# A change to a kernel

A Trainium2 kernel in raw Bass. Each change is traced through the code before it is run; then its result is given, and at the end why.

## The inputs

From the reference program:

~~~python
kernel_name = 'mk_adaln_d1_jaxref_r4_ac8eb7'
~~~

The reference program's inputs, by name, type and shape:

~~~text
L0_attn_input_tensor: float32 [8, 1024, 256]
L0_attn_Wx: float32 [512, 256]
L0_attn_Wz: float32 [512, 256]
L0_attn_conv_w: float32 [512, 1, 4]
L0_attn_conv_b: float32 [512]
L0_attn_Wb: float32 [512, 512]
L0_attn_Wc: float32 [512, 512]
L0_attn_Wdt: float32 [8, 512]
L0_attn_b_dt: float32 [8]
L0_attn_log_a: float32 [8]
L0_attn_d_param: float32 [8]
L0_attn_gn_w: float32 [512]
L0_attn_gn_b: float32 [512]
L0_attn_Wout: float32 [256, 512]
L0_ffn_attention_mask: float32 [4, 1, 1024, 1024]
L0_ffn_position_ids: int32 [4, 1024]
L0_ffn_router_w: float32 [256, 1]
L0_ffn_router_b: float32 [1]
L0_ffn_wq: float32 [256, 256]
L0_ffn_wk: float32 [256, 256]
L0_ffn_wv: float32 [256, 256]
L0_ffn_wo: float32 [256, 256]
L0_ffn_w1: float32 [256, 1024]
L0_ffn_w2: float32 [1024, 256]
L0_ffn_ln1: float32 [256]
L0_ffn_ln2: float32 [256]
L0_c: float32 [8, 256]
L0_wmod: float32 [256, 1536]
~~~

## The kernel

This version passes the check below. Parts that the changes do not touch are left out, as marked.

~~~python
from contextlib import ExitStack
import concourse.bass as bass
from concourse import mybir
from concourse.alu_op_type import AluOpType as ALU
F32 = mybir.dt.float32
BF16 = mybir.dt.bfloat16
I32 = mybir.dt.int32
U32 = mybir.dt.uint32
ACT = mybir.ActivationFunctionType
AX = mybir.AxisListType
P = 128
NB, L, D = 8, 1024, 256
MB = 4
INNER, HEADS, STATE, TAPS = 512, 8, 64, 4
T = L // P
KD, KC = D // P, INNER // P
HALF = L // 2
NG = 4
ROWS = 3 * NG
FH, HD, F = 16, 16, 1024
KSEL = L // 8
NSEL = KSEL - 1
# ... lines 23 to 27 left out
ROUND = 12582912.0
TWO_PI = (6.28125, 0.0019352436065673828, 6.35732715934e-08)
# ... lines 30 to 36 stand in the diff
def later(b):
    return not isinstance(b, int) or b > 0
class Chain:
    def __init__(self, sem, name):
        self.sem, self.name, self.k = sem, name, 0
    def __call__(self, eng, b, ins):
        ins.then_inc(self.sem, 1)
        self.k += 1
        eng.wait_ge(self.sem, at(self.sem, b, self.k))
    def end(self):
        assert self.k == CHAINS[self.name], (self.name, self.k)
        self.k = 0
class Ring:
    def __init__(self, banks, filled, drained):
        self.banks, self.filled, self.drained = banks, filled, drained
    def bank(self, q):
        return self.banks[q % 4]
    def full(self, b, q):
        return self.filled[q % 4], at(self.filled[q % 4], b, q // 4 + 1)
    def read(self, b, q):
        return self.drained[q % 4], at(self.drained[q % 4], b, q // 4 + 1)
def adaln_block(nc, x, wxT, wzT, wbT, wcT, wdtT, woT, cols, bdt, loga, mask, pos, rw, rb,
                wqkv, wo, w1, w2, lncols, cT, wmod, out):
    ctx = ExitStack()
    with ctx:
        def sb(name, shape, dt=F32):
            return ctx.enter_context(nc.sbuf_tensor(name, shape, dt))
        def chunk(c):
            return slice((c % 4) * P, (c % 4) * P + P)
        def sig(name, per=1):
            sem = ctx.enter_context(nc.semaphore(name))
            PER_BATCH[id(sem)] = per
            return sem
        mod_d = nc.dram_tensor("mod_scratch", (NB, 6 * D), F32, kind="Internal").ap()
        x1_d = nc.dram_tensor("x1_scratch", (L, D), F32, kind="Internal").ap()
        wx_s = sb("wx_s", [P, KD, INNER])
# ... lines 73 to 106 left out
        mc = sb("mc", [P, 4])
        modrow = sb("modrow", [P, 4, D])
        xr = sb("xr", [P, T, D])
        hT = sb("hT", [P, KD, L])
# ... lines 111 to 114 left out
        CT = sb("CT", [P, 2, KC, HALF])
        EC = sb("EC", [P, KC * L])
# ... lines 117 to 156 left out
        den = sb("den", [P, FH])
# ... lines 158 to 167 left out
        h2 = EC[:, 0:T * D].rearrange("p (t n) -> p t n", t=T)
        wog_s = CT[:, 0, 0:2, :].rearrange("p a n -> p (a n)").rearrange("p (k n) -> p k n", k=KC)
        rwc, cg, sg = CT[:, 1, 0, 0:D], CT[:, 1, 0, D:2 * D], CT[:, 1, 1, 0:D]
# ... lines 171 to 182 left out
        scr = EC[:, 0:2048].rearrange("p (h n) -> p h n", h=FH)
        AT = EC[:, 2048:4096].rearrange("p (h n) -> p h n", h=FH)
# ... lines 185 to 190 left out
        Pm = Mt[:, 0, :].rearrange("p (t n) -> p t n", t=T)
        mrows = Mt[:, 1, :]
# ... lines 193 to 201 stand in the diff
        junkd = Mt[:, 0, 0:2 * D].rearrange("p (a n) -> p a n", a=2)
        mcin_s = sb("mcin_s", [P, KD, NB])
        mcin = mcin_s[:, :, :]
        wmod_s = xT[:, 0:3, :].rearrange("p k n -> p (k n)")[:, 0:KD * 6 * D].rearrange("p (k n) -> p k n", k=KD)
        mod8 = CT[0:NB, 1, :, :].rearrange("p a n -> p (a n)")[:, 0:6 * D]
        sgn8, abs8 = EC[0:NB, L:L + D], EC[0:NB, L + D:L + 2 * D]
        ps = [ctx.enter_context(nc.psum_tensor(f"ps{i}", [P, 512], F32)) for i in range(8)]
# ... lines 209 to 263 left out
        hn2_ready = sig("hn2_ready", T)
        w_ready = sig("w_ready", T)
        rows2_ready = sig("folded_rows_ready")
        c0_ready = sig("router_constant_ready")
        gd_ready = sig("gated_by_dve_ready", 4)
# ... lines 269 to 275 stand in the diff
        xs_loaded = sig("xs_gathered", 16)
        m_loaded = sig("mask_gathered", 16)
# ... lines 278 to 282 left out
        fs2_ready = sig("ffn_rms2_ready")
        frr2_ready = sig("ffn_rms2_inv")
# ... lines 285 to 290 stand in the diff
        mx_ready = sig("max_ready", 4)
        prob_ready = sig("prob_ready", FH)
        hnb_ready = sig("ffn_hn2_ready")
        so_ready = sig("proc_ready")
        scattered = sig("scattered", 16)
        def ring(name, banks, jobs):
# ... lines 297 to 308 stand in the diff
        first_loads = ((bdt_s[:, :], bdt), (arow[:, :], loga.partition_broadcast(P)), (cols_s[:, :, :], cols), (wx_s[:, :, :], kp(wxT)),
# ... lines 310 to 316 left out
        def _(sp):
            sp.dma_start(mcin, cT.rearrange("(k p) n -> p k n", p=P)).then_inc(mload, 16)
            sp.dma_start(wmod_s[:, :, 0:2 * D], kp(wmod)[:, :, 0:2 * D]).then_inc(mload, 16)
            sp.dma_start(xin[:, :, :], x[0, :, :].rearrange("(t p) n -> p t n", p=P)).then_inc(x_loaded, 16)
            sp.dma_start(wmod_s[:, :, 2 * D:], kp(wmod)[:, :, 2 * D:]).then_inc(mload2, 16)
            for dst, src in first_loads:
                sp.dma_start(dst, src).then_inc(wload, 16)
            for dst, src in mixer_loads:
                sp.dma_start(dst, src).then_inc(wload2, 16)
            for dst, src in ffn_loads:
                sp.dma_start(dst, src).then_inc(fload, 16)
# ... lines 328 to 330 left out
            def loads(b):
                if later(b):
                    sp.wait_ge(so_ready, at(so_ready, b - 1, 1))
                if later(b):
                    sp.wait_ge(scattered, at(scattered, b - 1, 16))
# ... lines 336 to 340 left out
            def prefetch(b):
                sp.wait_ge(sc_filled, at(sc_filled, b, 8))
                sp.wait_ge(bt_filled, at(bt_filled, b, 4))
                sp.dma_start(xin[:, :, :], x[bass.ds(b + 1, 1), :, :].rearrange("a (t p) n -> p (a t) n", p=P)
                             ).then_inc(x_loaded, 16)
            def stores(b):
                for j in range(4):
                    rows = slice(2 * j, 2 * j + 2)
                    sp.wait_ge(x1_ready, at(x1_ready, b, j + 1))
                    sp.dma_start(x1_d[2 * j * P:2 * (j + 1) * P, :].rearrange("(t p) n -> p t n", p=P),
                                 xr[:, rows, :]).then_inc(x1_stored, 16)
                for j in range(4):
# ... lines 353 to 359 stand in the diff
            for b in range(1, NB - 1):
                loads(b)
                prefetch(b)
                stores(b)
# ... lines 364 to 370 stand in the diff
            g = nc.gpsimd
# ... lines 372 to 376 left out
            def ln_in(b, half):
                q, o = slice(4 * half, 4 * half + 4), 3 * half
                pool.wait_ge(var_ready, at(var_ready, b, half + 1))
                g.tensor_tensor(rstd[:, q], rstd[:, q], mhalf[:, q], ALU.pow).then_inc(rstd_ready, 1)
                pool.wait_ge(rstd_ready, at(rstd_ready, b, o + 1))
                g.tensor_tensor(mrs[:, q], mv[:, q, 0], rstd[:, q], ALU.mult).then_inc(rstd_ready, 1)
                pool.wait_ge(rstd_ready, at(rstd_ready, b, o + 2))
                g.tensor_tensor(mrs[:, q], mrs[:, q], negone[:, q], ALU.mult).then_inc(rstd_ready, 1)
            link(g.memset(ident[:, :], 0.0))
            link(g.affine_select(out=ident[:, :], in_=ident[:, :], compare_op=ALU.not_equal, fill=1.0,
                                 base=0, pattern=[[-1, P]], channel_multiplier=1))
# ... lines 388 to 391 left out
            link(g.affine_select(out=tri[:, :], in_=tri[:, :], compare_op=ALU.is_gt, fill=0.0,
                                 base=0, pattern=[[1, P]], channel_multiplier=-1))
            link(g.memset(causal[:, :, :], 0.0))
            link(g.affine_select(out=causal[:, :, :], in_=causal[:, :, :], compare_op=ALU.is_ge, fill=MASKED,
                                 base=0, pattern=[[0, 4], [1, P]], channel_multiplier=-1))
# ... lines 397 to 409 left out
            link(g.affine_select(out=upto[:, :], in_=upto[:, :], compare_op=ALU.is_ge, fill=0.0,
                                 base=0, pattern=[[1, P]], channel_multiplier=-1))
# ... lines 412 to 464 left out
            def fold_rows(b):
# ... lines 466 to 468 left out
                g.tensor_tensor(sg, modrow[:, 1, :], modrow[:, 3, :], ALU.mult).then_inc(rows2_ready, 1)
            def out_(b):
# ... lines 471 to 473 left out
                for half in range(2):
                    for k in range(2):
                        s = slice(half * HALF, (half + 1) * HALF)
                        pool.wait_ge(yn_ready, at(yn_ready, b, half * KC + k + 1))
                        g.tensor_tensor(xT[:, k, s], xT[:, k, s], zs[:, k, s], ALU.mult).then_inc(g_ready, 1)
                for j in range(4):
# ... lines 480 to 493 stand in the diff
                pool.wait_ge(gidx_ready, at(gidx_ready, b, 1))
                pool.wait_ge(x1_stored, at(x1_stored, b, 64))
                take_waits()
                g.indirect_dma_start(xs, None, x1_d[:, :], bass.IndirectOffsetOnAxis(ap=xidx[:, 0:1], axis=0)
                                     ).then_inc(xs_loaded, 16)
                g.indirect_dma_start(mrows, None, mask, bass.IndirectOffsetOnAxis(ap=midx[:, 0:1], axis=0)
                                     ).then_inc(m_loaded, 16)
# ... lines 501 to 526 stand in the diff
                carry_columns(b, 0, range(KC))
# ... lines 528 to 538 left out
        def _(act):
# ... lines 540 to 543 left out
            a.activation(mod8[:, 0:2 * D], ps[4][0:NB, :], ACT.Copy).then_inc(setup_act, 1)
# ... lines 545 to 547 left out
            for j in (1, 2):
                act.wait_ge(setup_pe, j + 2)
                a.activation(mod8[:, 2 * j * D:2 * (j + 1) * D], ps[4 + j][0:NB, :], ACT.Copy).then_inc(setup_act, 1)
            def ln_apply(b, half):
                act.wait_ge(rstd_ready, at(rstd_ready, b, 3 * half + 3))
# ... lines 553 to 568 stand in the diff
                    for k in range(KC):
                        s = xT[:, k, half * HALF:(half + 1) * HALF]
                        a.activation(s, s, ACT.Identity, bias=gab[:, 3, k:k + 1], scale=gab[:, 2, k:k + 1]
                                     ).then_inc(yn_ready, 1)
            def second_norm(b):
                for j in range(4):
                    act.wait_ge(mrsb_ready, at(mrsb_ready, b, j + 1))
                    for t in (2 * j, 2 * j + 1):
                        a.activation(h2[:, t, :], xr[:, t, :], ACT.Identity, bias=mrsb[:, t:t + 1],
                                     scale=rstdb[:, t:t + 1]).then_inc(hn2_ready, 1)
# ... lines 579 to 585 stand in the diff
                        ins = a.activation(xcv[:, m, o:o + HALF], bank[:, :], ACT.Copy)
                        ins.then_inc(proj.drained[q % 4], 1)
            def last_tap(b, half):
# ... lines 589 to 595 stand in the diff
            def x_silu(b, half, pair):
                for m in (2 * pair, 2 * pair + 1):
                    s = xT[:, m, half * HALF:(half + 1) * HALF]
                    act.wait_ge(conv_ready, at(conv_ready, b, half * KC + m + 1))
                    a.activation(s, s, ACT.Silu).then_inc(xT_ready, 1)
            def z_silu(b, half, pair):
                for m in (2 * pair, 2 * pair + 1):
                    q = J_Z + half * KC + m
                    act.wait_ge(*proj.full(b, q))
                    a.activation(zs[:, m, half * HALF:(half + 1) * HALF], proj.bank(q)[:, :], ACT.Silu
                                 ).then_inc(proj.drained[q % 4], 1)
            def softplus(b):
                a.preload_act_table_set("natural_log_exp_and_others")
                act.wait_ge(u_ready, at(u_ready, b, 1))
                a.activation(ue, ue, ACT.Exp, scale=-1.0).then_inc(l_ready, 1)
                act.wait_ge(l_ready, at(l_ready, b, 1))
                a.activation(ul, ue, ACT.Ln, bias=1.0).then_inc(l_ready, 1)
# ... lines 613 to 636 left out
            def scan(b, last):
# ... lines 638 to 644 left out
                def tokens(c):
# ... lines 646 to 651 left out
                    a.activation(XB[:, c % 2, 0, :], ps[6][:, :], ACT.Copy).then_inc(Xd_ready, 1)
                decay(0)
                tokens(0)
                for c in range(1, T):
                    tokens(c)
# ... lines 657 to 662 stand in the diff
                    act.wait_ge(*ffn.full(b, F_WROW + j))
                    bank = ffn.bank(F_WROW + j)
                    ins = a.activation(wrow[:, j * HALF:(j + 1) * HALF], bank[:, :], ACT.Copy)
                    ins.then_inc(ffn.drained[(F_WROW + j) % 4], 1)
            def ffn_hnT(b):
                act.wait_ge(*ffn.full(b, F_HNT))
                bank = ffn.bank(F_HNT)
                ins = a.activation(hnT_, bank[:, 0:D], ACT.Copy)
                ins.then_inc(ffn.drained[F_HNT % 4], 1)
# ... lines 672 to 678 stand in the diff
                a.activation(sc_[:, :, :], ang[:, :, :], ACT.Sin).then_inc(sin_ready, 1)
            def ffn_qT(b):
                for j, dst in ((F_QT, qT), (F_KT, kT)):
                    act.wait_ge(*ffn.full(b, j))
                    bank = ffn.bank(j)
                    ins = a.activation(dst.rearrange("p m n -> p (m n)"), bank[:, :], ACT.Copy)
                    ins.then_inc(ffn.drained[j % 4], 1)
            def ffn_softmax(b):
                for h in range(FH):
                    if h % 4 == 0:
                        act.wait_ge(mx_ready, at(mx_ready, b, h // 4 + 1))
                    a.activation(scr[:, h, 0:NSEL], scr[:, h, 0:NSEL], ACT.Exp, bias=mx[:, h:h + 1],
                                 accum_out=den[:, h:h + 1]).then_inc(prob_ready, 1)
            def ffn_AT(b):
                for j in range(4):
                    act.wait_ge(*ffn.full(b, F_AT + j))
                    bank = ffn.bank(F_AT + j)
                    ins = a.activation(AT[0:NSEL, 4 * j:4 * j + 4, :].rearrange("p t n -> p (t n)"),
# ... lines 697 to 706 stand in the diff
                ins = a.activation(hnT_, bank[:, 0:D], ACT.Copy)
                ins.then_inc(ffn.drained[F_HNBT % 4], 1)
            def ffn_gelu(b):
                for j in range(2):
                    act.wait_ge(*ffn.full(b, F_W1 + j))
                    bank = ffn.bank(F_W1 + j)
                    ins = a.activation(gT[:, 4 * j:4 * j + 4, :].rearrange("p t n -> p (t n)"), bank[:, :],
# ... lines 714 to 721 stand in the diff
                if f is None:
# ... lines 723 to 768 left out
                    ffn_gelu(f)
# ... lines 770 to 775 stand in the diff
            batch(0, None)
            for b in range(1, NB - 1):
                batch(b, b - 1)
            batch(NB - 1, NB - 2, last=True)
# ... lines 780 to 793 left out
        def _(dve):
# ... lines 795 to 802 left out
            def ln_stats(b, tiles):
                dve.wait_ge(x_loaded, at(x_loaded, b, 16))
                for t in tiles:
                    ins = v.bn_stats(st6[:, t, :], xin[:, t, :])
                    if t % 4 == 3:
# ... lines 808 to 814 stand in the diff
                q = slice(4 * half, 4 * half + 4)
# ... lines 816 to 850 left out
            def conv(b, half, m2):
                pair = (2 * m2, 2 * m2 + 1)
                for tap in range(TAPS - 1):
                    for m in pair:
# ... lines 855 to 861 left out
                        elif m == pair[1]:
                            chV(dve, b, ins)
            def conv_first_half(b):
# ... lines 865 to 871 stand in the diff
            def dt_rows(b):
                dve.wait_ge(*proj.full(b, J_DT))
                v.tensor_scalar(uq, proj.bank(J_DT)[:, 0:256], bdt_s[:, :], None, ALU.add
                                ).then_inc(proj.drained[J_DT % 4], 1)
            def dt_cols(b):
                dve.wait_ge(*proj.full(b, J_UT))
                src = proj.bank(J_UT)[:, 0:256].rearrange("p (t q r) -> p q t r", t=2, q=4)[:, :, :, 0:HEADS]
                v.tensor_copy(ut.rearrange("p (q t h) -> p q t h", q=4, t=2), src
                              ).then_inc(proj.drained[J_UT % 4], 1)
                dve.wait_ge(*proj.read(b, J_UT))
                v.scalar_tensor_tensor(ue, ut, -1.0, ut, ALU.mult, ALU.max).then_inc(u_ready, 1)
            def decay_steps(b):
                dve.wait_ge(l_ready, at(l_ready, b, 2))
                chD(dve, b, v.scalar_tensor_tensor(dtt, ut, 0.0, ul, ALU.max, ALU.add))
                v.tensor_tensor(da.rearrange("p (c h) -> p c h", c=T), dtt.rearrange("p (c h) -> p c h", c=T),
                                arow[:, :].unsqueeze(1).broadcast_to([P, T, HEADS]), ALU.mult).then_inc(da_ready, 1)
# ... lines 888 to 1069 left out
            def ffn_onehot(b):
                dve.wait_ge(G_ready, at(G_ready, b, T))
                chR(dve, b, v.tensor_tensor(rank[:, :], later_[:, :], above[:, :], ALU.subtract))
                dve.wait_ge(*ffn.full(b, F_RANK))
                v.tensor_tensor(rank[:, :], rank[:, :], ffn.bank(F_RANK)[:, 0:T], ALU.add
                                ).then_inc(ffn.drained[F_RANK % 4], 1)
                dve.wait_ge(*ffn.read(b, F_RANK))
# ... lines 1077 to 1079 left out
            def ffn_pick(b):
                v.tensor_scalar(moff[:, :], boff[:, :], float((MB - 1) * L), None, ALU.min)
                dve.wait_ge(*ffn.full(b, F_IDX))
                bank = ffn.bank(F_IDX)
                ins = v.tensor_copy(self_[:, 0:1], bank[:, 0:1])
                ins.then_inc(ffn.drained[F_IDX % 4], 1)
                dve.wait_ge(*ffn.read(b, F_IDX))
                v.tensor_copy(xidx[:, :], self_[:, 0:1])
                v.tensor_scalar(gidx[:, :], self_[:, 0:1], boff[:, :], None, ALU.add)
# ... lines 1089 to 1094 stand in the diff
                take_waits()
                chR(dve, b, v.bn_aggr(sm[:, 8:10], st1[:, :]))
# ... lines 1097 to 1110 left out
                v.tensor_scalar(hn, hs, sm[:, 3:4], None, ALU.mult).then_inc(hn_ready, 1)
# ... lines 1112 to 1132 left out
            def ffn_rope(b):
# ... lines 1134 to 1136 left out
                ins.then_inc(ffn.drained[F_QK % 4], 1)
                dve.wait_ge(*ffn.read(b, F_QK))
# ... lines 1139 to 1148 left out
                v.tensor_tensor(qkr[:, :, :, 0:HD].rearrange("p s h n -> p (s h) n"),
                                qk.rearrange("p (h n) -> p h n", n=HD),
                                rt.rearrange("p (h n) -> p h n", n=HD), ALU.add).then_inc(rope_ready, 1)
                dve.wait_ge(*ffn.full(b, F_MSEL))
# ... lines 1153 to 1162 stand in the diff
                                           ALU.mult, ALU.add).then_inc(ffn.drained[q % 4], 1)
# ... lines 1164 to 1180 stand in the diff
                bank = ffn.bank(q)
                ins = v.tensor_tensor(x1s, hs, bank[:, 0:D], ALU.add)
                ins.then_inc(ffn.drained[q % 4], 1)
# ... lines 1184 to 1188 left out
                v.tensor_scalar(hn, x1s, sm[:, 5:6], None, ALU.mult).then_inc(hnb_ready, 1)
            def ffn_end(b):
                q = F_W2
                dve.wait_ge(*ffn.full(b, q))
                bank = ffn.bank(q)
                ins = v.tensor_tensor(x1s, x1s, bank[:, 0:D], ALU.add)
                ins.then_inc(ffn.drained[q % 4], 1)
# ... lines 1196 to 1199 left out
                v.tensor_tensor(x1s, x1s, xs, ALU.add).then_inc(so_ready, 1)
                chR.end()
            def batch(b, f, last=False):
# ... lines 1203 to 1209 left out
                    ffn_onehot(f)
                conv(b, 1, 1)
# ... lines 1212 to 1219 stand in the diff
                if f is not None:
# ... lines 1221 to 1230 stand in the diff
                    ffn_x1(f)
                    ffn_end(f)
# ... lines 1233 to 1238 left out
            batch(NB - 1, NB - 2, last=True)
            f = NB - 1
            out_(f)
# ... lines 1242 to 1252 stand in the diff
        def _(pe):
            t_ = nc.tensor
            def modulation(j):
                for k in range(KD):
# ... lines 1257 to 1270 left out
            def ln_in(b, half):
                if later(b):
                    if half == 0:
                        pe.wait_ge(Eg_ready, at(Eg_ready, b - 1, 2 * T))
                    else:
# ... lines 1276 to 1282 stand in the diff
                    ins.then_inc(proj.filled[q % 4], 1)
            def project(b, q, w, m, rhs, nk, half, first=False):
                if q >= 4:
                    pe.wait_ge(*proj.read(b, q - 4))
                bank = proj.bank(q)
                for k in range(nk):
                    if first and k % 2 == 0:
                        pe.wait_ge(xT_ready, at(xT_ready, b, 4 * half + k + 2))
                    ins = t_.matmul(bank[:, :], w[:, k, m * P:(m + 1) * P],
# ... lines 1292 to 1300 stand in the diff
            def dt_proj(b):
                pe.wait_ge(xT_ready, at(xT_ready, b, 8))
                pe.wait_ge(*proj.read(b, J_DT - 4))
# ... lines 1304 to 1307 left out
                ins.then_inc(proj.filled[J_DT % 4], 1)
            def dt_cols(b):
                pe.wait_ge(*proj.read(b, J_UT - 4))
                pe.wait_ge(*proj.read(b, J_DT))
                for i in range(2):
                    ins = t_.transpose(proj.bank(J_UT)[:, i * P:(i + 1) * P], uq[:, i * P:(i + 1) * P], ident[:, :])
                ins.then_inc(proj.filled[J_UT % 4], 1)
            def decay_sums(b):
                pe.wait_ge(*proj.read(b, J_CUM - 4))
# ... lines 1317 to 1321 left out
            def bc_proj(b, half, ms):
                for m in ms:
                    project(b, J_BC[half][m], wb_s if m < KC else wc_s, m % KC, xT, KC, half, first=m == 0)
# ... lines 1325 to 1460 left out
            def ffn_turn(b, q, src):
                if q >= 4:
                    pe.wait_ge(*ffn.read(b, q - 4))
                bank = ffn.bank(q)
                for k in range(KD):
                    ins = t_.transpose(bank[:, k * P:(k + 1) * P], src[:, k * P:(k + 1) * P], ident[:, :])
                ins.then_inc(ffn.filled[q % 4], 1)
# ... lines 1468 to 1485 left out
            def ffn_qkv(b):
                pe.wait_ge(*ffn.read(b, F_HNT))
                for q, o, w in ((F_QK, 0, 2 * D), (F_V, 2 * D, D)):
# ... lines 1489 to 1494 left out
                    ins.then_inc(ffn.filled[q % 4], 1)
            def ffn_qT(b):
                pe.wait_ge(rope_ready, at(rope_ready, b, 1))
                for s in range(2):
                    if F_QT + s >= 4:
                        pe.wait_ge(*ffn.read(b, F_QT + s - 4))
                    bank = ffn.bank(F_QT + s)
                    for m in range(4):
                        ins = t_.transpose(bank[:, m * P:(m + 1) * P],
                                           qkr[:, s, 4 * m:4 * m + 4, :].rearrange("p h n -> p (h n)"), ident[:, :])
                    ins.then_inc(ffn.filled[(F_QT + s) % 4], 1)
            def ffn_scores(b):
# ... lines 1507 to 1543 stand in the diff
            def ffn_w1(b):
                pe.wait_ge(*ffn.read(b, F_HNBT))
                for j in range(2):
                    if F_W1 + j >= 4:
                        pe.wait_ge(*ffn.read(b, F_W1 + j - 4))
# ... lines 1549 to 1554 left out
                    ins.then_inc(ffn.filled[(F_W1 + j) % 4], 1)
            def ffn_w2(b):
                if F_W2 >= 4:
                    pe.wait_ge(*ffn.read(b, F_W2 - 4))
                bank = ffn.bank(F_W2)
                pe.wait_ge(*ffn.read(b, F_W1 + 1))
                for f in range(FT):
                    ins = t_.matmul(bank[:, 0:D], gT[:, f, :], w2_s[:, f, :], start=f == 0, stop=f == FT - 1)
                ins.then_inc(ffn.filled[F_W2 % 4], 1)
            def batch(b, f):
# ... lines 1565 to 1574 stand in the diff
                x_proj(b, 1, range(4))
# ... lines 1576 to 1582 left out
                if f is None:
                    pe.wait_ge(wload2, 16 * len(mixer_loads))
# ... lines 1585 to 1597 stand in the diff
                    ffn_turn(f, F_HNT, hn)
                    ffn_mask(f)
                bc_proj(b, 1, (0,))
# ... lines 1601 to 1614 left out
                bc_proj(b, 1, (5,))
                if f is not None:
# ... lines 1617 to 1627 stand in the diff
                    ffn_turn(f, F_HNBT, hn)
# ... lines 1629 to 1652 left out
            ffn_qT(f)
# ... lines 1654 to 1661 stand in the diff
            ffn_w1(f)
# ... lines 1663 to 1699 left out
~~~

## The check

Each version is built for the chip and then run in the instruction-level simulator with its race detector on. The run must end, and the outputs must be finite and agree with the reference within bounds. A version can fail by a data race, a semaphore race, a deadlock, NaN or inf, wrong values, a read of memory that it has not written, or a refusal by the build. The simulator fills memory that was never written with NaN and refuses most reads of bytes that still belong to an earlier tile.

## Change 1, to the kernel above

~~~diff
--- before.py
+++ after.py
@@ -30,7 +30,7 @@
 SD_MOD, SD_MIX, SD_ALL = 10, 12, 16
 SP_ALL = 45
 DT_FLOOR = 2.0 ** -60
-CHAINS = {"A": 4, "V": 9, "D": 7, "S": 3, "G": 20, "R": 33, "O": 8}
+CHAINS = {"A": 4, "V": 9, "D": 7, "S": 3, "G": 20, "R": 44}
 PER_BATCH = {}
 def at(sem, b, k):
     return b * PER_BATCH[id(sem)] + k
@@ -193,9 +193,10 @@
         mT = XB[:, 0, :, :].rearrange("p a b -> p (a b)").rearrange("p (t n) -> p t n", t=T)
         gT = XB[:, 1, :, :].rearrange("p a b -> p (a b)").rearrange("p (t n) -> p t n", t=FT)
         ftmp = sb("ftmp", [P, 8, D])
-        xs, hs, hn, vs, ob, x1s, hnT_, oT_ = (ftmp[:, i, :] for i in range(8))
+        xs, hs, hn, vza, vzb, x1s, hnT_, oT_ = (ftmp[:, i, :] for i in range(8))
         hnT = hnT_.rearrange("p (k n) -> p k n", k=KD)
         oT = oT_.rearrange("p (k n) -> p k n", k=KD)
+        vz = ftmp[:, 3:5, :].rearrange("p a n -> p (a n)").rearrange("p (h n) -> p h n", h=FH)
         msel = Sbd[:, 0, :]
         junk = oT_
         junkt = XB[:, 1, :, :].rearrange("p a b -> p (a b)")
@@ -269,7 +270,7 @@
         wcol_ready = sig("wcol_ready")
         base_ready = sig("base_ready", 4)
         x1_stored = sig("x1_stored", 64)
-        base_stored = sig("base_stored", 64)
+        base_stored = [sig(f"base_stored{j}", 16) for j in range(4)]
         G_ready = sig("compare_ready", T)
         P_ready = sig("onehot_ready", T)
         gidx_ready = sig("gidx_ready")
@@ -285,6 +286,8 @@
         hn_ready = sig("ffn_hn_ready")
         mclamp_ready = sig("mask_clamped")
         qkz_ready = sig("rope_pad_zero")
+        vz_ready = sig("v_pad_zero")
+        pn_ready = sig("prob_normalised", 4)
         ang_ready = sig("angles_ready")
         sin_ready = sig("sin_ready")
         rope_ready = sig("rope_ready")
@@ -297,12 +300,14 @@
             return Ring(banks, [sig(f"{name}_filled{i}", len(range(i, jobs, 4))) for i in range(4)],
                         [sig(f"{name}_drained{i}", len(range(i, jobs, 4))) for i in range(4)])
         proj = ring("proj", ps[0:4], 49)
-        ffn = ring("ffn", ps[4:8], 27)
-        J_H, J_X, J_Z, J_DT, J_UT, J_CUM, J_L, J_R, J_EC = 0, 4, 12, 28, 30, 32, 37, 38, 41
+        ffn = ring("ffn", ps[4:8], 26)
+        J_Z, J_DT, J_UT, J_CUM, J_L, J_R, J_EC = 12, 28, 30, 32, 37, 38, 41
+        J_H = ((0, 1), (4, 5))
+        J_X = ((2, 3, 6, 7), (8, 9, 10, 11))
         J_BC = ((20, 21, 22, 23, 24, 25, 26, 27), (29, 31, 33, 34, 35, 36, 39, 40))
-        (F_WROW, F_RANK, F_IDX, F_HNT, F_MT, F_MSEL, F_QK, F_V, F_QT, F_KT, F_SC, F_AT, F_AV, F_OT, F_WO,
-         F_HNBT, F_W1, F_W2) = 0, 2, 3, 4, 5, 7, 8, 9, 10, 11, 12, 16, 20, 21, 22, 23, 24, 26
-        chA, chV, chD, chS, chG, chR, chO = (Chain(sig("chain" + c, CHAINS[c]), c) for c in "AVDSGRO")
+        (F_WROW, F_RANK, F_IDX, F_HNT, F_MT, F_MSEL, F_QK, F_V, F_QT, F_KT, F_SC, F_AT, F_AV, F_WO,
+         F_HNBT, F_W1, F_W2) = 0, 2, 3, 4, 5, 7, 8, 9, 10, 11, 12, 16, 20, 21, 22, 23, 25
+        chA, chV, chD, chS, chG, chR = (Chain(sig("chain" + c, CHAINS[c]), c) for c in "AVDSGR")
         block = ctx.enter_context(nc.Block())
         def kp(w):
             return w.rearrange("(k p) n -> p k n", p=P)
@@ -353,7 +358,7 @@
                     rows = slice(2 * j, 2 * j + 2)
                     sp.wait_ge(base_ready, at(base_ready, b, j + 1))
                     sp.dma_start(out[bass.ds(b * L + 2 * j * P, 2 * P), :].rearrange("(t p) n -> p t n", p=P),
-                                 h2[:, rows, :]).then_inc(base_stored, 16)
+                                 h2[:, rows, :]).then_inc(base_stored[j], 16)
             loads(0)
             prefetch(0)
             stores(0)
@@ -364,7 +369,8 @@
             loads(NB - 1)
             stores(NB - 1)
             sp.wait_ge(x1_stored, at(x1_stored, NB - 1, 64))
-            sp.wait_ge(base_stored, at(base_stored, NB - 1, 64))
+            for j in range(4):
+                sp.wait_ge(base_stored[j], at(base_stored[j], NB - 1, 16))
             sp.wait_ge(scattered, at(scattered, NB - 1, 16))
         @block.gpsimd
         def _(pool):
@@ -480,14 +486,6 @@
                     pool.wait_ge(var2_ready, at(var2_ready, b, j + 1))
                     q = slice(2 * j, 2 * j + 2)
                     g.tensor_tensor(rstdb[:, q], rstdb[:, q], mhalf[:, q], ALU.pow).then_inc(rstd2_ready, 1)
-            def base(b, j):
-                q = slice(2 * j, 2 * j + 2)
-                pool.wait_ge(hn2_ready, at(hn2_ready, b, 2 * j + 2))
-                for i, row in enumerate((cg, sg)):
-                    chO(pool, b, g.tensor_tensor(h2[:, q, :], h2[:, q, :],
-                                                 row.unsqueeze(1).broadcast_to([P, 2, D]),
-                                                 ALU.add if i else ALU.mult))
-                g.tensor_tensor(h2[:, q, :], h2[:, q, :], xr[:, q, :], ALU.add).then_inc(base_ready, 1)
             def take_waits():
                 g.tensor_tensor(spare[:, 0:1], mhalf[:, 0:1], mhalf[:, 1:2], ALU.mult)
             def gather(b):
@@ -501,26 +499,22 @@
                 g.indirect_dma_start(posi[:, :], None, pos, bass.IndirectOffsetOnAxis(ap=midx[:, 0:1], axis=0)
                                      ).then_inc(pos_loaded, 16)
                 g.memset(qkr[:, :, :, HD:2 * HD], 0.0).then_inc(qkz_ready, 1)
+                g.memset(vz[:, :, :], 0.0).then_inc(vz_ready, 1)
             def small_pow(b, before, after, col):
                 pool.wait_ge(before, at(before, b, 1))
                 g.tensor_tensor(sm[:, col + 1:col + 2], sm[:, col:col + 1], mhalf[:, 0:1], ALU.pow
                                 ).then_inc(after, 1)
             def scatter(b):
                 pool.wait_ge(so_ready, at(so_ready, b, 1))
-                pool.wait_ge(base_stored, at(base_stored, b, 64))
+                for j in range(4):
+                    pool.wait_ge(base_stored[j], at(base_stored[j], b, 16))
                 take_waits()
                 g.indirect_dma_start(out, bass.IndirectOffsetOnAxis(ap=gidx[0:NSEL, 0:1], axis=0),
                                      x1s[0:NSEL, :], None).then_inc(scattered, 16)
             def ffn_first(b):
-                pool.wait_ge(G_ready, at(G_ready, b, T))
-                base(b, 0)
-                base(b, 1)
                 gather(b)
                 small_pow(b, fv_ready, fr_ready, 0)
                 small_pow(b, fs_ready, frr_ready, 2)
-                base(b, 2)
-                base(b, 3)
-                chO.end()
                 small_pow(b, fs2_ready, frr2_ready, 4)
             def rest(b, f, last=False):
                 carry(b, 0)
@@ -553,16 +547,13 @@
                 for t in range(4 * half, 4 * half + 4):
                     a.activation(xin[:, t, :], xin[:, t, :], ACT.Identity, bias=mrs[:, t:t + 1],
                                  scale=rstd[:, t:t + 1]).then_inc(xn_ready, 1)
-            def ln_in(b):
+            def ln_rows(b, half):
                 act.wait_ge(mc_ready, at(mc_ready, b, 1))
-                for half in range(2):
-                    for k in range(KD):
-                        q = J_H + half * KD + k
-                        act.wait_ge(*proj.full(b, q))
-                        bank = proj.bank(q)
-                        act_in = a.activation(hT[:, k, half * HALF:(half + 1) * HALF], bank[:, :], ACT.Identity,
-                                              bias=mc[:, k:k + 1], scale=mc[:, 2 + k:3 + k])
-                        act_in.then_inc(proj.drained[q % 4], 1)
+                for k in range(KD):
+                    q = J_H[half][k]
+                    act.wait_ge(*proj.full(b, q))
+                    a.activation(hT[:, k, half * HALF:(half + 1) * HALF], proj.bank(q)[:, :], ACT.Identity,
+                                 bias=mc[:, k:k + 1], scale=mc[:, 2 + k:3 + k]).then_inc(proj.drained[q % 4], 1)
             def gn_apply(b):
                 act.wait_ge(gcoef_ready, at(gcoef_ready, b, 1))
                 for half in range(2):
@@ -579,7 +570,7 @@
             def x_copies(b, tiles):
                 for half, ms in tiles:
                     for m in ms:
-                        q = J_X + half * KC + m
+                        q = J_X[half][m]
                         act.wait_ge(*proj.full(b, q))
                         bank = proj.bank(q)
                         o = TAPS - 1 + half * HALF
@@ -589,7 +580,7 @@
                 if later(b):
                     act.wait_ge(out_filled, at(out_filled, b - 1, 2 * half + 2))
                 for m in range(KC):
-                    act.wait_ge(*proj.read(b, J_X + half * KC + m))
+                    act.wait_ge(*proj.read(b, J_X[half][m]))
                     o = TAPS - 1 + half * HALF
                     a.activation(xT[:, m, half * HALF:(half + 1) * HALF], xcv[:, m, o:o + HALF], ACT.Identity,
                                  bias=cols_s[:, m, 4:5], scale=cols_s[:, m, 3:4]).then_inc(tap_ready, 1)
@@ -657,6 +648,7 @@
                     decay(c)
                 if not last:
                     ln_apply(b + 1, 0)
+                    ln_rows(b + 1, 0)
                     ln_apply(b + 1, 1)
             def ffn_wrow(b):
                 for j in range(2):
@@ -672,7 +664,10 @@
             def ffn_v(b):
                 act.wait_ge(*ffn.full(b, F_V))
                 bank = ffn.bank(F_V)
-                ins = a.activation(vs, bank[:, 0:D], ACT.Copy)
+                act.wait_ge(vz_ready, at(vz_ready, b, 1))
+                for e in range(2):
+                    ins = a.activation(vz[:, e::2, e * HD:(e + 1) * HD],
+                                       bank[:, 0:D].rearrange("p (i e n) -> p i e n", e=2, n=HD)[:, :, e, :], ACT.Copy)
                 ins.then_inc(ffn.drained[F_V % 4], 1)
             def ffn_sin(b):
                 act.wait_ge(ang_ready, at(ang_ready, b, 1))
@@ -697,10 +692,8 @@
                                        bank[0:NSEL, :], ACT.Copy)
                     ins.then_inc(ffn.drained[(F_AT + j) % 4], 1)
             def ffn_oT(b):
-                act.wait_ge(*ffn.full(b, F_OT))
-                bank = ffn.bank(F_OT)
-                ins = a.activation(oT_, bank[:, 0:D], ACT.Copy)
-                ins.then_inc(ffn.drained[F_OT % 4], 1)
+                act.wait_ge(*ffn.full(b, F_AV))
+                a.activation(oT_, ffn.bank(F_AV)[:, 0:D], ACT.Copy).then_inc(ffn.drained[F_AV % 4], 1)
             def ffn_hnbT(b):
                 act.wait_ge(*ffn.full(b, F_HNBT))
                 bank = ffn.bank(F_HNBT)
@@ -714,8 +707,9 @@
                                        ACT.Gelu_apprx_tanh)
                     ins.then_inc(ffn.drained[(F_W1 + j) % 4], 1)
             def batch(b, f, last=False):
-                ln_in(b)
-                x_copies(b, ((0, (0, 1, 2, 3)), (1, (0,))))
+                x_copies(b, ((0, (0, 1)),))
+                ln_rows(b, 1)
+                x_copies(b, ((0, (2, 3)), (1, (0,))))
                 if f is not None:
                     gn_apply(f)
                 x_copies(b, ((1, (1, 2, 3)),))
@@ -770,6 +764,7 @@
                 ec(b, 1)
                 scan(b, last)
             ln_apply(0, 0)
+            ln_rows(0, 0)
             ln_apply(0, 1)
             act.wait_ge(wload, 16 * len(first_loads))
             a.activation(arow[:, :], arow[:, :], ACT.Exp).then_inc(setup_act, 1)
@@ -808,7 +803,7 @@
                         chA(dve, b, ins)
             def mod_column(b):
                 if later(b):
-                    dve.wait_ge(*proj.read(b - 1, J_H + 3))
+                    dve.wait_ge(*proj.read(b - 1, J_H[1][1]))
                 v.tensor_copy(mc[:, :], mcol[:, :, bass.ds(b, 1)].rearrange("p a n -> p (a n)")
                               ).then_inc(mc_ready, 1)
             def ln_var(b, half):
@@ -865,7 +860,7 @@
                 if later(b):
                     dve.wait_ge(out_filled, at(out_filled, b - 1, 4))
                     dve.wait_ge(cd_filled, at(cd_filled, b - 1, 2 * T))
-                dve.wait_ge(*proj.read(b, J_X + 7))
+                dve.wait_ge(*proj.read(b, J_X[1][3]))
                 chV(dve, b, v.memset(xcv[:, :, 0:TAPS - 1], 0.0))
                 conv(b, 0, 0)
                 conv(b, 0, 1)
@@ -1089,6 +1084,13 @@
                 v.tensor_scalar(midx[:, :], self_[:, 0:1], moff[:, :], None, ALU.add).then_inc(gidx_ready, 1)
                 dve.wait_ge(gidx_ready, at(gidx_ready, b, 1))
                 chR(dve, b, v.tensor_scalar(boff[:, :], boff[:, :], float(L), None, ALU.add))
+            def base(b, j):
+                q = slice(2 * j, 2 * j + 2)
+                dve.wait_ge(hn2_ready, at(hn2_ready, b, 2 * j + 2))
+                for row, op in ((cg, ALU.mult), (sg, ALU.add)):
+                    chR(dve, b, v.tensor_tensor(h2[:, q, :], h2[:, q, :],
+                                                row.unsqueeze(1).broadcast_to([P, 2, D]), op))
+                v.tensor_tensor(h2[:, q, :], h2[:, q, :], xr[:, q, :], ALU.add).then_inc(base_ready, 1)
             def ffn_norm(b):
                 dve.wait_ge(xs_loaded, at(xs_loaded, b, 16))
                 chR(dve, b, v.bn_stats(st1[:, :], xs))
@@ -1153,10 +1155,10 @@
                 v.tensor_copy(msel, ffn.bank(F_MSEL)[:, 0:P]).then_inc(ffn.drained[F_MSEL % 4], 1)
             def ffn_scores(b):
                 dve.wait_ge(*ffn.read(b, F_MSEL))
-                dve.wait_ge(base_stored, at(base_stored, b, 64))
                 for r in range(4):
                     q, h = F_SC + r, slice(4 * r, 4 * r + 4)
                     dve.wait_ge(*ffn.full(b, q))
+                    dve.wait_ge(base_stored[r], at(base_stored[r], b, 16))
                     v.scalar_tensor_tensor(scr[:, h, 0:NSEL],
                                            ffn.bank(q)[:, :].rearrange("p (m n) -> p m n", m=4)[:, :, 0:NSEL],
                                            float(HD) ** -0.5, msel[:, 0:NSEL].unsqueeze(1).broadcast_to([P, 4, NSEL]),
@@ -1164,17 +1166,14 @@
                     dve.wait_ge(*ffn.read(b, q))
                     chR(dve, b, v.tensor_reduce(mx[:, h], scr[:, h, 0:NSEL], AX.X, ALU.max))
                     v.tensor_scalar(mx[:, h], mx[:, h], -1.0, None, ALU.mult).then_inc(mx_ready, 1)
-            def ffn_o(b):
-                dve.wait_ge(prob_ready, at(prob_ready, b, FH))
-                chR(dve, b, v.reciprocal(den[:, :], den[:, :]))
-                q = F_AV
-                dve.wait_ge(*ffn.full(b, q))
-                bank = ffn.bank(q)
-                ins = v.tensor_tensor(ob.rearrange("p (m r n) -> p r m n", m=4, r=4),
-                                      bank[:, 0:D].rearrange("p (m r n) -> p r m n", m=4, r=4),
-                                      den[:, :].rearrange("p (r m) -> p r m", r=4).unsqueeze(3)
-                                      .broadcast_to([P, 4, 4, HD]), ALU.mult)
-                ins.then_inc(ffn.drained[q % 4], 1)
+            def ffn_probs(b):
+                for r in range(4):
+                    h = slice(4 * r, 4 * r + 4)
+                    dve.wait_ge(prob_ready, at(prob_ready, b, 4 * r + 4))
+                    chR(dve, b, v.reciprocal(den[:, h], den[:, h]))
+                    v.tensor_tensor(scr[:, h, 0:NSEL], scr[:, h, 0:NSEL],
+                                    den[:, h].unsqueeze(2).broadcast_to([P, 4, NSEL]), ALU.mult
+                                    ).then_inc(pn_ready, 1)
             def ffn_x1(b):
                 q = F_WO
                 dve.wait_ge(*ffn.full(b, q))
@@ -1212,8 +1211,8 @@
                 chV.end()
                 if f is not None:
                     ffn_pick(f)
+                    base(f, 0)
                     ffn_norm(f)
-                if f is not None:
                     ffn_maskT(f)
                 dt_rows(b)
                 dt_cols(b)
@@ -1221,10 +1220,12 @@
                     ffn_rope(f)
                 decay_steps(b)
                 if f is not None:
+                    for j in range(1, 4):
+                        base(f, j)
                     ffn_scores(f)
                 decay_parts(b)
                 if f is not None:
-                    ffn_o(f)
+                    ffn_probs(f)
                 left_rows(b)
                 state_weights(b)
                 if f is not None:
@@ -1242,11 +1243,14 @@
             ffn_rank(f)
             ffn_onehot(f)
             ffn_pick(f)
+            base(f, 0)
             ffn_norm(f)
             ffn_maskT(f)
             ffn_rope(f)
+            for j in range(1, 4):
+                base(f, j)
             ffn_scores(f)
-            ffn_o(f)
+            ffn_probs(f)
             ffn_x1(f)
             ffn_end(f)
         @block.tensor
@@ -1276,7 +1280,9 @@
                         pe.wait_ge(Mt_ready, at(Mt_ready, b - 1, 2 * T))
                 pe.wait_ge(xn_ready, at(xn_ready, b, 4 * half + 4))
                 for k in range(KD):
-                    q = J_H + half * KD + k
+                    q = J_H[half][k]
+                    if q >= 4:
+                        pe.wait_ge(*proj.read(b, q - 4))
                     for i in range(4):
                         ins = t_.transpose(proj.bank(q)[:, i * P:(i + 1) * P],
                                            xin[:, 4 * half + i, k * P:(k + 1) * P], ident[:, :])
@@ -1292,9 +1298,9 @@
                                     rhs[:, k, half * HALF:(half + 1) * HALF], start=k == 0, stop=k == nk - 1)
                 ins.then_inc(proj.filled[q % 4], 1)
             def x_proj(b, half, ms):
-                pe.wait_ge(*proj.read(b, J_H + (2 * half + 2) - 1))
+                pe.wait_ge(*proj.read(b, J_H[half][1]))
                 for m in ms:
-                    project(b, J_X + half * KC + m, wx_s, m, hT, KD, half)
+                    project(b, J_X[half][m], wx_s, m, hT, KD, half)
             def z_proj(b, half, ms):
                 for m in ms:
                     project(b, J_Z + half * KC + m, wz_s, m, hT, KD, half)
@@ -1507,37 +1513,40 @@
                 pe.wait_ge(*ffn.read(b, F_KT))
                 for r in range(4):
                     pe.wait_ge(*ffn.read(b, F_SC + r - 4))
-                    q = slice(32 * r, 32 * r + 32)
-                    for m in range(4):
+                for m in range(4):
+                    for r in range(4):
+                        q = slice(32 * r, 32 * r + 32)
                         ins = t_.matmul(ffn.bank(F_SC + r)[:, m * P:m * P + NSEL], qT[q, m, :], kT[q, m, 0:NSEL],
                                         start=True, stop=True)
-                    ins.then_inc(ffn.filled[(F_SC + r) % 4], 1)
+                        if m == 3:
+                            ins.then_inc(ffn.filled[(F_SC + r) % 4], 1)
             def ffn_AT(b):
                 for r in range(4):
                     if F_AT + r >= 4:
                         pe.wait_ge(*ffn.read(b, F_AT + r - 4))
                     bank = ffn.bank(F_AT + r)
-                    pe.wait_ge(prob_ready, at(prob_ready, b, 4 * r + 4))
+                    pe.wait_ge(pn_ready, at(pn_ready, b, r + 1))
                     for m in range(4):
                         ins = t_.transpose(bank[0:NSEL, m * P:(m + 1) * P], scr[:, 4 * r + m, 0:NSEL], ident[:, :])
                     ins.then_inc(ffn.filled[(F_AT + r) % 4], 1)
             def ffn_av(b):
-                if F_AV >= 4:
-                    pe.wait_ge(*ffn.read(b, F_AV - 4))
+                pe.wait_ge(*ffn.read(b, F_AV - 4))
                 bank = ffn.bank(F_AV)
                 pe.wait_ge(*ffn.read(b, F_V))
                 for r in range(4):
                     pe.wait_ge(*ffn.read(b, F_AT + r))
-                    for m in range(4):
-                        o = (4 * m + r) * HD
-                        ins = t_.matmul(bank[:, o:o + HD], AT[0:NSEL, 4 * r + m, :], vs[0:NSEL, o:o + HD],
-                                        start=True, stop=True)
+                for k in range(KD):
+                    for e in range(2):
+                        for i in range(4):
+                            h = 8 * k + 2 * i + e
+                            ins = t_.matmul(bank[32 * i:32 * i + 32, k * P:(k + 1) * P], vz[0:NSEL, h, :],
+                                            AT[0:NSEL, 4 * (h % 4) + h // 4, :], start=e == 0, stop=e == 1)
                 ins.then_inc(ffn.filled[F_AV % 4], 1)
             def ffn_wo(b):
                 if F_WO >= 4:
                     pe.wait_ge(*ffn.read(b, F_WO - 4))
                 bank = ffn.bank(F_WO)
-                pe.wait_ge(*ffn.read(b, F_OT))
+                pe.wait_ge(*ffn.read(b, F_AV))
                 for k in range(KD):
                     ins = t_.matmul(bank[:, 0:D], oT[:, k, :], fwo_s[:, k, :], start=k == 0, stop=k == KD - 1)
                 ins.then_inc(ffn.filled[F_WO % 4], 1)
@@ -1565,10 +1574,11 @@
                 ln_in(b, 0)
                 if f is not None:
                     output(f, T - 1)
-                ln_in(b, 1)
                 if f is None:
                     pe.wait_ge(wload, 16 * len(first_loads))
-                x_proj(b, 0, range(3))
+                x_proj(b, 0, (0, 1))
+                ln_in(b, 1)
+                x_proj(b, 0, (2,))
                 if f is not None:
                     gn_stats(f)
                 x_proj(b, 0, (3,))
@@ -1585,13 +1595,13 @@
                     pe.wait_ge(setup_dve, SD_MIX)
                     pe.wait_ge(setup_pool, SP_ALL)
                     pe.wait_ge(setup_act, 6)
-                bc_proj(b, 0, (0, 1, 2, 3, 4))
+                bc_proj(b, 0, (0, 1, 2))
                 if f is not None:
                     ffn_rank(f)
-                bc_proj(b, 0, (5, 6))
+                bc_proj(b, 0, (3,))
                 if f is not None:
                     ffn_idx(f)
-                bc_proj(b, 0, (7,))
+                bc_proj(b, 0, (4, 5, 6, 7))
                 dt_proj(b)
                 if f is not None:
                     pe.wait_ge(hn_ready, at(hn_ready, f, 1))
@@ -1617,11 +1627,8 @@
                     ffn_av(f)
                 decay_rows(b)
                 if f is not None:
-                    pe.wait_ge(*ffn.read(f, F_AV))
-                    ffn_turn(f, F_OT, ob)
+                    ffn_wo(f)
                 bc_proj(b, 1, (6,))
-                if f is not None:
-                    ffn_wo(f)
                 bc_proj(b, 1, (7,))
                 if f is not None:
                     pe.wait_ge(hnb_ready, at(hnb_ready, f, 1))
@@ -1654,8 +1661,6 @@
             ffn_scores(f)
             ffn_AT(f)
             ffn_av(f)
-            pe.wait_ge(*ffn.read(f, F_AV))
-            ffn_turn(f, F_OT, ob)
             ffn_wo(f)
             pe.wait_ge(hnb_ready, at(hnb_ready, f, 1))
             ffn_turn(f, F_HNBT, hn)
~~~

### Trace

**1. Hunks in order.**
- `CHAINS`: "O" removed, "R" 33 to 44.
- `ftmp` slots 3 and 4 become `vz`, [P, 16, 32].
- `base_stored` becomes four semaphores of 16 per batch; new `vz_ready` (1) and `pn_ready` (4).
- The `ffn` ring goes from 27 jobs to 26; `F_OT` is dropped; `J_H` and `J_X` are renumbered.
- SP: store j increments `base_stored[j]`; four final waits.
- Pool: `base` and the `G_ready` wait removed; `vz` memset added; `scatter` waits four times.
- ACT: `ln_in` becomes `ln_rows`, moved; `ffn_v` makes two strided copies; `ffn_oT` reads `F_AV`.
- DVE: `base` added; per-r store waits in `ffn_scores`; `ffn_o` becomes `ffn_probs`.
- PE: ring wait in `ln_in`; scores loops swapped; `ffn_AT` waits `pn_ready`; new `ffn_av`; batch reordered.

**2. Chain R count.** `base` adds 2 links times 4 calls, 8. `ffn_probs` has 4 links against the 1 of `ffn_o`. 33 + 8 + 3 = 44, which matches. The chain list "AVDSGR" omits O.

**3. Ring numbers.** F_AV 20, F_WO 21, F_HNBT 22, F_W1 23 and 24, F_W2 25: 26 jobs, per-bank counts 7, 7, 6, 6. `ffn_w2` waits read(21) and read(24); `ffn_wo` waits read(17) and read(20). PE's proj order is 0, 1, 2, 3, 4, 5, 6, 7, 8 to 11. ACT drains 0, 1 (in the previous `scan`), 2, 3, 4, 5, 6, 7, 8. Jobs 4 and 5 wait read(0) and read(1). The orders agree, so no cycle forms among these jobs.

**4. Does `ln_rows(b + 1, 0)` ahead of `ln_apply(b + 1, 1)` deadlock?** It needs `mc_ready` for b+1 and PE `ln_in(b+1, 0)`, which waits `Eg_ready` at the end of batch b and `xn_ready` 4, given by the `ln_apply(b + 1, 0)` just before. `mod_column(b+1)` waits read(b, 5), long past. In the passing code `ln_apply(b+1, 1)` came before the `mc_ready` wait; now it comes after. The position of `mod_column` in the DVE program is left out. For batch 0, `ln_rows(0, 0)` now precedes the `arow` Exp that increments `setup_act`; what DVE waits on before `mod_column(0)` is also left out. The printed PE wait `setup_act` 6 lies after `ln_in`, so the printed lines show no cycle.

**5. `hT` write moved earlier.** `ln_rows(b+1, 0)` waits full(b+1, 0), an increment on a later PE instruction than the `z_proj(b)` matmuls that read `hT`. The Trainium skill, "TensorE: Matmul & The Clock Gate", states that matmuls complete in program order, and a transpose is a matmul. The write follows the reads.

**6. `vz` memset against earlier readers.** Pool's `gather(b)` waits `gidx_ready` for b. DVE gives it after `ffn_pick` waits full(F_IDX) for b, which PE fills after `ffn_av(b-1)`. The old reads of `vz` are finished. ACT waits `vz_ready` before its copies. The copies write `vz[:, 0::2, 0:16]` and `vz[:, 1::2, 16:32]`: disjoint bytes, shape [P, 8, 16] on both sides. Only the second increments `drained`. The first copy is covered because the ACT queue is a strict FIFO, stated in the Trainium skill, "PSUM — Partial Sum Buffer"; that page gives queue order, and this is the thinnest guard so far.

**7. Values of `ffn_av`.** Source view `(i e n)`: head 2i+e lands in `vz[:, 2i+e]`, half e. For k=0, e=0, i=0: h=0, output partitions 0 to 31, lhsT [127, 32], rhs `AT[0:127, 0, :]` [127, 128]. For k=1, e=1, i=3: h=15, partitions 96 to 127, AT index 15. The output row is 32i + 16e + n in chunk k, feature 128k + 32i + 16e + n = 16h + n. Correct. The old code used slot 4r+m for head 4m+r; h=4m+r gives 4*(h%4)+h//4 = 4r+m, the same map. Contraction starts at partition 0, so all are one row tile.

**8. Written-bits.** Each `start` clears bank by quadrant i. Per quadrant the order is k0 start, k0 accumulate, k1 start, k1 accumulate. No group is open when another starts in its quadrant. All 128 partitions by columns 0:256 are written, exactly what `ffn_oT` reads.

**9. `ffn_probs`.** It waits `prob_ready` 4r+4, chains the reciprocal, then scales `scr` in place, slot 4r+m by `den` slot 4r+m. PE transposes wait `pn_ready` r+1. Next batch's Exp into `den` waits `mx_ready`, later on DVE. Could the DVE position deadlock? `ffn_probs` stands where `ffn_o` stood, after `decay_parts(b)`, and PE's `ffn_AT` now needs it. If `decay_parts` waited on PE work behind `ffn_AT`, there would be a cycle; those lines are left out. `ffn_av` precedes `decay_rows(b)`, and `decay_sums` serves J_CUM.

**10. Scores loop.** All four bank waits come first. Row tile r writes bank `F_SC + r`: four distinct banks, single start/stop matmuls, fill at m=3. No two row tiles share a bank.

**11. `scr` over `h2`.** `h2[:, 2j:2j+2]` is EC columns 512j to 512j+511; `scr[:, 4r:4r+4]` is 512r to 512r+511. The wait on `base_stored[r]` covers exactly those bytes. `AT` lies at 2048 and beyond, outside `h2`. Each semaphore has one DMA per batch, waited at 16.

**12. Moving `base` to DVE: which waits go?** Gone is `pool.wait_ge(G_ready, T)`. DVE waits `G_ready` T in `ffn_onehot`, before `ffn_pick` and `base`. `base` reads `cg` and `sg`. `fold_rows` writes `sg` on Pool with `.then_inc(rows2_ready, 1)`. Before, writer and reader shared Pool. Does DVE wait for it? `base` waits only `hn2_ready`. `rwc`, the neighbouring view of `CT`, and the semaphores `rows2_ready`, `c0_ready`, `w_ready` point to a router consumer; its lines are left out. The printed path through `hn2_ready` runs from ACT `second_norm`, which waits `mrsb_ready`. Whether DVE has already seen `rows2_ready` before `ffn_onehot` rests on unseen lines, so no fault is shown.

**13. Later writers of `cg`, `sg`, `xr`.** These sit in `CT[:, 1]`. `base(f, 1..3)` now run after `decay_steps(b)`. The half-1 projections that write `CT` half 1 are `bc_proj(b, 1, m)` for m of 4 and above; `bc_proj(b, 1, (5,))` precedes `ffn_av`, near `ffn_AT`. PE's `ffn_AT(r=0)` waits read(F_SC), which DVE gives after `base_stored[0]` and after all `base` calls in DVE order. The place of m=4 and its drain are left out. In the passing code that drain was protected through `base_stored` 64 in `ffn_scores`. Now read(F_SC) follows `base(f, 3)` on the DVE queue, so the same route still lies after the last read of `cg`.

**14. Deadlock through stores.** SP `stores(b)` waits `base_ready` j+1; DVE gives all four before `ffn_scores` waits on the stores. `gather` needs only `x1_stored`, issued earlier. No cycle.

**15. Forecast.** Counts, ring order, index maps and written-bits all close. No printed line shows a certain fault. The riskiest new access is DVE's `base` reading `cg` and `sg` with no printed `rows2_ready` wait, with the pair of `vz` copies under one increment next; the latter is closed by `act.wait_ge(vz_ready, ...)` and `pe.wait_ge(*ffn.read(b, F_V))`. A race is the likeliest failure, a deadlock from the moved `ln_rows` second. A pass is forecast.

Verdict before the run: it passes the check (chance of passing: 62 in 100).

### Result

The version passed the check. It also gave the right result on a Trainium2 chip.

## Why change 1 passed

A near version failed with a semaphore race:

~~~text
SemaphoreRace: DVE (I-4120) waits for semaphore $163 base_stored >= 16, which can be met by SP (I-89) (incremented it to 16) and also by SP (I-95) (incremented it to 64): on hardware the wait may pass after either.
~~~

From that version to this one:

~~~diff
--- before.py
+++ after.py
@@ -271,5 +271,5 @@
         base_ready = sig("base_ready", 4)
         x1_stored = sig("x1_stored", 64)
-        base_stored = sig("base_stored", 64)
+        base_stored = [sig(f"base_stored{j}", 16) for j in range(4)]
         G_ready = sig("compare_ready", T)
         P_ready = sig("onehot_ready", T)
@@ -359,5 +359,5 @@
                     sp.wait_ge(base_ready, at(base_ready, b, j + 1))
                     sp.dma_start(out[bass.ds(b * L + 2 * j * P, 2 * P), :].rearrange("(t p) n -> p t n", p=P),
-                                 h2[:, rows, :]).then_inc(base_stored, 16)
+                                 h2[:, rows, :]).then_inc(base_stored[j], 16)
             loads(0)
             prefetch(0)
@@ -370,5 +370,6 @@
             stores(NB - 1)
             sp.wait_ge(x1_stored, at(x1_stored, NB - 1, 64))
-            sp.wait_ge(base_stored, at(base_stored, NB - 1, 64))
+            for j in range(4):
+                sp.wait_ge(base_stored[j], at(base_stored[j], NB - 1, 16))
             sp.wait_ge(scattered, at(scattered, NB - 1, 16))
         @block.gpsimd
@@ -506,5 +507,6 @@
             def scatter(b):
                 pool.wait_ge(so_ready, at(so_ready, b, 1))
-                pool.wait_ge(base_stored, at(base_stored, b, 64))
+                for j in range(4):
+                    pool.wait_ge(base_stored[j], at(base_stored[j], b, 16))
                 take_waits()
                 g.indirect_dma_start(out, bass.IndirectOffsetOnAxis(ap=gidx[0:NSEL, 0:1], axis=0),
@@ -1157,5 +1159,5 @@
                     q, h = F_SC + r, slice(4 * r, 4 * r + 4)
                     dve.wait_ge(*ffn.full(b, q))
-                    dve.wait_ge(base_stored, at(base_stored, b, 16 * r + 16))
+                    dve.wait_ge(base_stored[r], at(base_stored[r], b, 16))
                     v.scalar_tensor_tensor(scr[:, h, 0:NSEL],
                                            ffn.bank(q)[:, :].rearrange("p (m n) -> p m n", m=4)[:, :, 0:NSEL],
~~~

The easiest place to break is the overlay of `scr` on `h2` in `EC`. Store j reads `h2[:, rows, :]`, columns 512j to 512j+511, and `ffn_scores` trip r = j overwrites 127 of every 128 of those columns through `scr[:, h, 0:NSEL]`. The kernel before the change waited for all four stores at once, `at(base_stored, b, 64)`. The change waits store by store, and that holds because each store has its own semaphore: `.then_inc(base_stored[j], 16)` with `dve.wait_ge(base_stored[r], at(base_stored[r], b, 16))`. One DMA per batch feeds each semaphore, so 16 means that store is complete.

The near version kept one semaphore and waited for `16 * r + 16`. Its message reports that DVE (I-4120) waits for `base_stored >= 16`, which I-89 or I-95 can meet; these are likely the first and the last store of batch 0. The rule comes from the message and from the Trainium skill, "DMA: Bandwidth & Descriptors": when DMAs in flight share a semaphore, completions of a later one can fill the count before the earlier one has landed, and HWDGE completion is not in issue order. On a chip the scores could then overwrite `h2` rows that are still being stored (not run).

The trace in hindsight. Step 11 decided it: "Each semaphore has one DMA per batch, waited at 16." It stated the fact without testing a shared count as the alternative. Step 13 is false on one point: it places `cg`, `sg` and `xr` in `CT[:, 1]`, but `xr` is its own tensor, `sb("xr", [P, T, D])`, and the step never checks its later writers. Step 14's "needs only `x1_stored`" holds only among the store semaphores, since `gather` also waits `gidx_ready`. Steps 4, 9, 12 and 13 rested on left-out lines; step 13 also guessed what protected the `CT` drain in the passing code, and step 6 closed on ACT queue order alone. The pass settles these for the check: no deadlock from the moved `ln_rows` or from `ffn_probs`, and no race reported on `cg`, `sg` or the two `vz` copies. Step 15 named those as the riskiest accesses, whereas the near version failed on the `base_stored` wait.

To carry over. When a wait for the full count of several DMAs is split into a wait per DMA, check that each DMA in flight increments its own semaphore, or that each increment a wait does not count is ordered after that wait or after the increments it counts; without either, a partial count such as `16 * r + 16` on a shared one does not identify which transfer finished.
